# A change to a kernel

A Trainium2 kernel in Tile for eight cores. Each change is traced through the code before it is run; then its result is given, and at the end why.

## The inputs

From the reference program:

~~~python
kernel_name = 'mk_decoder_postln_d1_seqx_r4_c9a954'
~~~

The reference program's inputs, by name, type and shape, before any split over the cores:

~~~text
x: bfloat16 [32, 128, 512]
ctx_2048: bfloat16 [32, 128, 512]
L0_attn_in_proj_w: bfloat16 [2192, 512]
L0_attn_conv_w: bfloat16 [1152, 4]
L0_attn_conv_b: bfloat16 [1152]
L0_attn_dt_bias: bfloat16 [16]
L0_attn_A_log: bfloat16 [16]
L0_attn_D: bfloat16 [16]
L0_attn_norm_w: bfloat16 [1024]
L0_attn_out_proj_w: bfloat16 [512, 1024]
L0_xattn_Wq: bfloat16 [512, 512]
L0_xattn_bq: bfloat16 [512]
L0_xattn_Wk: bfloat16 [512, 512]
L0_xattn_bk: bfloat16 [512]
L0_xattn_Wv: bfloat16 [512, 512]
L0_xattn_bv: bfloat16 [512]
L0_xattn_Wo: bfloat16 [512, 512]
L0_xattn_bo: bfloat16 [512]
L0_ffn_w_gate: bfloat16 [2048, 512]
L0_ffn_w_up: bfloat16 [2048, 512]
L0_ffn_w_down: bfloat16 [512, 2048]
~~~

## The kernel

This version passes the check below.

~~~python
import numpy as np
import ml_dtypes
import concourse.bass as bass
import concourse.tile as tile
from concourse import mybir
F32 = mybir.dt.float32
BF = mybir.dt.bfloat16
F16 = mybir.dt.float16
ALU = mybir.AluOpType
ACT = mybir.ActivationFunctionType
AX = mybir.AxisListType
ALL = ("core_a", "core_b", "hbm")
RG = [list(range(8))]
MAGIC = 12582912.0
HMAGIC = 1536.0
BMAGIC = 192.0
BIG = -1.0e30
def input_shard_spec():
    return {
        "x": (ALL, None, None),
        "ctx_2048": (ALL, None, None),
        "L0_attn_out_proj_w": (ALL, None),
        "L0_xattn_Wq": (ALL, None),
        "L0_xattn_Wk": (ALL, None),
        "L0_xattn_Wv": (ALL, None),
        "L0_xattn_Wo": (ALL, None),
        "L0_ffn_w_gate": (ALL, None),
        "L0_ffn_w_up": (ALL, None),
        "L0_ffn_w_down": (ALL, None),
    }
def _consts():
    p = np.arange(128)
    t = p % 8
    tri = (p[:, None] > p[None, :]).astype(float)
    caus = (p[:, None] <= p[None, :]).astype(float)
    e0 = np.zeros((128, 128))
    e0[0] = 1
    oneh = np.zeros((128, 128))
    mrow = np.zeros((128, 128))
    sel = np.zeros((128, 16, 128))
    for j in range(4):
        for r in range(8):
            oneh[32 * j + r] = t == r
            mrow[32 * j + r] = np.where(t != r, BIG, 0.0)
            sel[32 * j + 16 + r] = (t == r)[None, :]
        for b in range(16):
            sel[32 * j + b, b, :] = 1
    mxc = np.zeros((128, 4, 16))
    for r in range(8):
        mxc[:, :, r] = np.where(t != r, BIG, 0.0)[:, None]
    parts = dict(tri=tri, caus=caus, e0=e0, oneh=oneh, mrow=mrow, mxc=mxc.reshape(128, 64), sel=sel.reshape(128, 2048))
    return parts
def merge(a, b, na, nb):
    pa = pb = 0
    la = lb = True
    while la or lb:
        if la and (not lb or pa * nb <= pb * na):
            try:
                next(a)
            except StopIteration:
                la = False
            pa += 1
        else:
            try:
                next(b)
            except StopIteration:
                lb = False
            pb += 1
def chain(*gens):
    for g in gens:
        yield from g
def kernel(tc, ins, outs):
    nc = tc.nc
    out = outs[0]
    X = {k.replace("L0_", ""): v[tuple(slice(None) for _ in v.shape)] for k, v in ins.items()}
    from contextlib import ExitStack
    with ExitStack() as es:
        cp = es.enter_context(tc.tile_pool(name="consts", bufs=1, side="left"))
        wp = es.enter_context(tc.tile_pool(name="weights", bufs=1, side="left"))
        sp = es.enter_context(tc.tile_pool(name="small", bufs=4, side="left"))
        esL, esR = ExitStack(), ExitStack()
        lp = esL.enter_context(tc.tile_pool(name="early1", bufs=1, side="left"))
        ap = es.enter_context(tc.tile_pool(name="acts", bufs=1, side="right"))
        mp = esR.enter_context(tc.tile_pool(name="early2", bufs=1, side="right"))
        ppA = es.enter_context(tc.tile_pool(name="psA", bufs=2, space=bass.MemoryType.PSUM))
        ppB = es.enter_context(tc.tile_pool(name="psB", bufs=2, space=bass.MemoryType.PSUM))
        def psA(dt=F32):
            return ppA.tile([128, 2, 512 if dt == F32 else 1024], dt, tag="psA", name="psA")
        def psB(dt=F32):
            return ppB.tile([128, 2, 512 if dt == F32 else 1024], dt, tag="psB", name="psB")
        ident = cp.tile([128, 128], BF, name="ident")
        idc = nc.inline_tensor(np.eye(128).astype(ml_dtypes.bfloat16), name="c_ident")
        nc.scalar.dma_start(out=ident[:], in_=idc[:, :])
        xs = mp.tile([128, 4, 512], BF, name="xs")
        nc.sync.dma_start(out=xs[:], in_=X["x"].rearrange("b p d -> p b d"))
        W = X["attn_in_proj_w"]
        wb = lp.tile([128, 512], BF, name="wb")
        nc.scalar.dma_start(out=wb[:], in_=W[2048:2176, :])
        wdt = lp.tile([16, 512], BF, name="wdt")
        nc.scalar.dma_start(out=wdt[:], in_=W[2176:2192, :])
        wst = {}
        def load_w(g):
            w_ = lp.tile([128, 4, 512], BF, name="wst", bufs=2)
            nc.sync.dma_start(out=w_[:], in_=W[g * 512 : g * 512 + 512, :].rearrange("(m p) d -> p m d", p=128))
            wst[g] = w_
        load_w(2)
        load_w(3)
        cs = _consts()
        names = list(cs)
        allc = np.concatenate([cs[n] for n in names], axis=1).astype(ml_dtypes.bfloat16)
        ch = nc.inline_tensor(allc, name="c_all")
        ctile = cp.tile([128, allc.shape[1]], BF, name="ctile")
        convw = lp.tile([128, 9, 4], BF, name="convw")
        nc.scalar.dma_start(out=convw[:], in_=X["attn_conv_w"].rearrange("(m p) k -> p m k", p=128))
        K, o = {}, 0
        for n in names:
            K[n] = ctile[:, o : o + cs[n].shape[1]]
            o += cs[n].shape[1]
        def bcast(name, n):
            t_ = cp.tile([128, n], BF, name=name)
            nc.gpsimd.dma_start(out=t_[:], in_=X[name].unsqueeze(0).to_broadcast([128, n]))
            return t_
        dtb = bcast("attn_dt_bias", 16)
        alog = bcast("attn_A_log", 16)
        Dv = bcast("attn_D", 16)
        convb = lp.tile([128, 1024], BF, name="convb")
        nc.vector.memset(convb[:], 0.0)
        nc.scalar.dma_start(out=convb[0:1, :], in_=X["attn_conv_b"][0:1024].unsqueeze(0))
        cbbc = cp.tile([64, 2], BF, name="cbbc")
        nc.scalar.dma_start(out=cbbc[:], in_=X["attn_conv_b"][1024:1152].rearrange("(a p) -> p a", p=64))
        wout_n = lp.tile([64, 1024], BF, name="wout_n")
        nc.sync.dma_start(out=wout_n[:], in_=X["attn_out_proj_w"][:, :])
        nw = cp.tile([128, 8], BF, name="nw")
        nc.sync.dma_start(out=nw[:], in_=X["attn_norm_w"].rearrange("(m p) -> p m", p=128))
        wqkv_n = lp.tile([64, 3, 512], BF, name="wqkv_n")
        for i, n in enumerate(["Wq", "Wk", "Wv"]):
            nc.sync.dma_start(out=wqkv_n[:, i, :], in_=X["xattn_" + n][:, :])
        wo_n = lp.tile([64, 512], BF, name="wo_n")
        nc.sync.dma_start(out=wo_n[:], in_=X["xattn_Wo"][:, :])
        nc.scalar.dma_start(out=ctile[:], in_=ch[:, :])
        wf_n = lp.tile([128, 3, 1024], BF, name="wf_n")
        nc.sync.dma_start(out=wf_n[:, 0, :].rearrange("p (a d) -> p a d", a=2), in_=X["ffn_w_gate"].rearrange("(a p) d -> p a d", p=128))
        nc.sync.dma_start(out=wf_n[:, 1, :].rearrange("p (a d) -> p a d", a=2), in_=X["ffn_w_up"].rearrange("(a p) d -> p a d", p=128))
        for hf in range(2):
            nc.sync.dma_start(out=wf_n[64 * hf : 64 * hf + 64, 2, :], in_=X["ffn_w_down"][:, 1024 * hf : 1024 * hf + 1024])
        bqkv = cp.tile([16, 2, 32], BF, name="bqkv")
        bvb = cp.tile([128, 32], BF, name="bvb")
        bor = cp.tile([128, 512], BF, name="bor")
        nc.gpsimd.memset(bor[:], 0.0)
        def late_loads():
            load_w(0)
            nc.sync.dma_start(out=bvb[:], in_=X["xattn_bv"].rearrange("(h d) -> h d", h=16).unsqueeze(1).to_broadcast([16, 8, 32]))
            for i, n in enumerate(["bq", "bk"]):
                nc.sync.dma_start(out=bqkv[:, i, :], in_=X["xattn_" + n].rearrange("(h d) -> h d", h=16))
            nc.sync.dma_start(out=bor[0:1, :], in_=X["xattn_bo"].unsqueeze(0))
            load_w(1)
            cxs = lp.tile([128, 4, 512], BF, name="wst", bufs=2)
            nc.sync.dma_start(out=cxs[:], in_=X["ctx_2048"].rearrange("b p d -> p b d"))
            return cxs
        ones = cp.tile([128, 128], BF, name="ones")
        nc.vector.memset(ones[:], 1.0)
        onesf = cp.tile([128, 128], F32, name="onesf")
        nc.vector.memset(onesf[:], 1.0)
        mhalf = cp.tile([128, 4], F32, name="mhalf")
        nc.vector.memset(mhalf[:], -0.5)
        hpB = lp.tile([128, 4, 131], BF, name="hpB")
        nc.vector.memset(hpB[:, :, 0:3], 0.0)
        hpt = [lp.tile([128, 2, 4, 131], BF, name=f"hp{i}") for i in range(2)]
        for t_ in hpt:
            nc.vector.memset(t_[:, :, :, 0:3], 0.0)
        Dg = lp.tile([128, 9, 4, 128], BF, name="Dg")
        for ms in ((8, 9), (0, 4), (4, 8)):
            n = (ms[1] - ms[0]) * 4
            nc.gpsimd.affine_select(out=Dg[:, ms[0] : ms[1], :, :].rearrange("p m k c -> p (m k) c"), in_=convw[:, ms[0] : ms[1], :].rearrange("p m k -> p (m k)").unsqueeze(2).to_broadcast([128, n, 128]),
                                    pattern=[[0, n], [1, 128]], compare_op=ALU.is_equal, fill=0.0, base=0, channel_multiplier=-1)
        def transpose_act(src, dst, j, eng, ps):
            t_ = ps(BF)
            for c in range(4):
                nc.tensor.transpose(t_[:, 0, c * 128 : c * 128 + 128], src[:, c * 128 : c * 128 + 128], ident[:])
            o_ = dst[:, :, j * 128 : j * 128 + 128]
            i_ = t_[:, 0, :512].rearrange("p (c t) -> p c t", c=4)
            if eng == "a":
                nc.scalar.copy(o_, i_)
            else:
                nc.vector.tensor_copy(o_, i_)
        xT = lp.tile([128, 4, 512], BF, name="xT")
        for j in range(4):
            transpose_act(xs[:, j, :], xT, j, "av"[j % 2], psA)
        WINb = lp.tile([128, 4, 128], BF, name="WINb")
        WDT = lp.tile([128, 4, 16], BF, name="WDT")
        t_ = psB(BF)
        for c in range(4):
            nc.tensor.transpose(t_[:, 0, c * 128 : c * 128 + 128], wb[:, c * 128 : c * 128 + 128], ident[:])
        for c in range(4):
            nc.tensor.transpose(t_[:, 1, c * 16 : c * 16 + 16], wdt[:, c * 128 : c * 128 + 128], ident[:16, :16])
        nc.vector.tensor_copy(WDT[:].rearrange("p c o -> p (c o)"), t_[:, 1, :64])
        nc.scalar.copy(WINb[:].rearrange("p c o -> p (c o)"), t_[:, 0, :512])
        def win_pair(g, i, ps):
            w_ = wst[g]
            wt = lp.tile([128, 2, 4, 128], BF, name="wint", bufs=2)
            t_ = ps(BF)
            for mi in range(2):
                for c in range(4):
                    nc.tensor.transpose(t_[:, 0, mi * 512 + c * 128 : mi * 512 + c * 128 + 128], w_[:, 2 * i + mi, c * 128 : c * 128 + 128], ident[:])
            nc.scalar.copy(wt[:].rearrange("p m c o -> p (m c o)"), t_[:, 0, :])
            return wt
        def proj(w_, bank):
            for c in range(4):
                nc.tensor.matmul(bank, w_[:, c, :], xT[:, c, :], start=(c == 0), stop=(c == 3))
        Aneg = cp.tile([128, 16], F32, name="Aneg")
        nc.scalar.activation(Aneg[:], alog[:], ACT.Exp)
        nc.vector.tensor_scalar(Aneg[:], Aneg[:], -1.0, None, op0=ALU.mult)
        t_ = psA()
        for j in range(4):
            for c in range(4):
                nc.tensor.matmul(t_[:, 0, j * 16 : j * 16 + 16], xT[:, c, j * 128 : j * 128 + 128], WDT[:, c, :], start=(c == 0), stop=(c == 3))
        proj(WINb, t_[:, 1, :])
        dtt = cp.tile([128, 4, 16], F32, name="dtt")
        nc.vector.tensor_tensor(dtt[:], t_[:, 0, :64].rearrange("p (a b) -> p a b", a=4), dtb[:].unsqueeze(1).to_broadcast([128, 4, 16]), op=ALU.add)
        nc.vector.tensor_copy(hpB[:, :, 3:], t_[:, 1, :].rearrange("p (b l) -> p b l", b=4))
        za = cp.tile([128, 4, 16], F32, name="za")
        nc.scalar.activation(za[:], dtt[:], ACT.Abs)
        nc.scalar.activation(za[:], za[:], ACT.Exp, scale=-1.0)
        nc.scalar.activation(za[:], za[:], ACT.Ln, bias=1.0)
        nc.vector.tensor_scalar(dtt[:], dtt[:], 0.0, None, op0=ALU.max)
        nc.vector.tensor_tensor(dtt[:], dtt[:], za[:], op=ALU.add)
        Adt = cp.tile([128, 4, 16], F32, name="Adt")
        nc.vector.tensor_tensor(Adt[:], dtt[:], Aneg[:].unsqueeze(1).to_broadcast([128, 4, 16]), op=ALU.mult)
        hs = mp.tile([128, 4, 1024], BF, name="hs")
        def h_proj(q):
            wt = win_pair(2 + q // 2, q % 2, psB)
            t_ = psA()
            for i in range(2):
                proj(wt[:, i, :, :], t_[:, i, :])
            nc.vector.tensor_copy(hpt[q % 2][:, :, :, 3:], t_[:].rearrange("p m (b l) -> p m b l", b=4))
        def h_conv(q):
            hp = hpt[q % 2]
            t_ = psB()
            for i in range(2):
                m = 2 * q + i
                for b in range(4):
                    o_ = t_[:, i, b * 128 : b * 128 + 128]
                    for k in range(4):
                        nc.tensor.matmul(o_, hp[:, i, b, k : k + 128], Dg[:, m, k, :], start=(k == 0), stop=False)
                    nc.tensor.matmul(o_, K["e0"], convb[:, m * 128 : m * 128 + 128], start=False, stop=True)
            nc.scalar.activation(hs[:, :, q * 256 : q * 256 + 256].rearrange("p b (i c) -> p i b c", i=2), t_[:].rearrange("p i (b c) -> p i b c", b=4), ACT.Silu)
        BC = mp.tile([64, 2, 512], BF, name="BC")
        cbf = cp.tile([64, 2], F32, name="cbf")
        def bc_conv():
            t_ = psA()
            for i in range(2):
                for k in range(4):
                    nc.tensor.matmul(t_[:64, i, :], Dg[:, 8, k, i * 64 : i * 64 + 64], hpB[:, :, k : k + 128], start=(k == 0), stop=(k == 3))
            nc.vector.tensor_copy(cbf[:], cbbc[:])
            for i in range(2):
                nc.scalar.activation(BC[:, i, :], t_[:64, i, :], ACT.Silu, bias=cbf[:, i : i + 1])
        h_proj(0)
        h_proj(1)
        bc_conv()
        h_conv(0)
        cxs = late_loads()
        woutT = lp.tile([128, 8, 64], BF, name="woutT")
        wqkvT = lp.tile([128, 3, 4, 64], BF, name="wqkvT")
        woT = lp.tile([128, 4, 64], BF, name="woT")
        t_ = psA(BF)
        for m in range(8):
            nc.tensor.transpose(t_[:, 0, m * 64 : m * 64 + 64], wout_n[:, m * 128 : m * 128 + 128], ident[:64, :64])
        nc.vector.scalar_tensor_tensor(woutT[:], t_[:, 0, :512].rearrange("p (m o) -> p m o", m=8), 0.5, nw[:].unsqueeze(2).to_broadcast([128, 8, 64]), op0=ALU.mult, op1=ALU.mult)
        for i in range(3):
            for c in range(4):
                o = (i * 4 + c) * 64
                nc.tensor.transpose(t_[:, 1, o : o + 64], wqkv_n[:, i, c * 128 : c * 128 + 128], ident[:64, :64])
        nc.vector.tensor_copy(wqkvT[:].rearrange("p i c o -> p (i c o)"), t_[:, 1, :768])
        h_proj(2)
        h_conv(1)
        t_ = psA(BF)
        for m in range(4):
            nc.tensor.transpose(t_[:, 0, m * 64 : m * 64 + 64], wo_n[:, m * 128 : m * 128 + 128], ident[:64, :64])
        nc.vector.tensor_copy(woT[:].rearrange("p m o -> p (m o)"), t_[:, 0, :256])
        h_proj(3)
        h_conv(2)
        part = cp.tile([128, 4], F32, name="part")
        nc.vector.memset(part[:], 0.0)
        t_ = psA()
        for i in range(3):
            nc.scalar.activation(t_[:].rearrange("p a f -> p (a f)"), wf_n[:, i, :], ACT.Abs, accum_out=part[:, i : i + 1])
        h_conv(3)
        t_ = psA()
        nc.tensor.matmul(t_[:, 0, :4], onesf[:], part[:], start=True, stop=True)
        psum_s = cp.tile([128, 16], F32, name="psum_s")
        nc.vector.memset(psum_s[:], 0.0)
        nc.vector.tensor_copy(psum_s[:, :4], t_[:, 0, :4])
        WOUT = wp.tile([128, 8, 8, 64], BF, name="WOUT")
        WQKV = wp.tile([128, 8, 3, 4, 64], BF, name="WQKV")
        WO = wp.tile([128, 8, 4, 64], BF, name="WO")
        PSUMS = cp.tile([128, 8, 16], F32, name="PSUMS")
        DI = mp.tile([128, 16, 128], BF, name="DI")
        jobs = [(WQKV, wqkvT, "R p i c o -> S p R i c o"), (PSUMS, psum_s, "R p f -> S p R f"), (WOUT, woutT, "R p m o -> S p R m o"), (WO, woT, "R p m o -> S p R m o")]
        with tc.collective(replica_groups=RG, shared_outs=[j[0][:] for j in jobs], sems=4) as cc:
            incs = [cc.remote_dma_broadcast_einops(d[:], s_[:], remote_sem=cc.sems[i], repeat=pat) for i, (d, s_, pat) in enumerate(jobs)]
            nc.gpsimd.affine_select(out=DI[:], in_=Dv[:].unsqueeze(2).to_broadcast([128, 16, 128]), pattern=[[0, 16], [1, 128]], compare_op=ALU.is_equal, fill=0.0, base=0, channel_multiplier=-1)
            hd_, M_, YF, SQ = {}, {}, {}, {}
            def make_aT(b, i):
                aT = mp.tile([128, 8, 128], BF, name="aT", bufs=2)
                nc.gpsimd.affine_select(out=aT[:], in_=Adt[:, b, i * 8 : i * 8 + 8].unsqueeze(2).to_broadcast([128, 8, 128]), pattern=[[0, 8], [1, 128]], compare_op=ALU.is_ge, fill=0.0, base=0, channel_multiplier=-1)
                return aT
            def stage1(b):
                aT0 = make_aT(b, 0)
                aT1 = make_aT(b, 1)
                hd = mp.tile([128, 16, 64], BF, name="hd", bufs=2)
                nc.gpsimd.tensor_tensor(hd[:], hs[:, b, :].rearrange("p (h q) -> p h q", h=16), dtt[:, b, :].unsqueeze(2).to_broadcast([128, 16, 64]), op=ALU.mult)
                hd_[b] = hd
                t_ = psA()
                nc.tensor.matmul(t_[:, 0, :128], BC[:, 0, b * 128 : b * 128 + 128], BC[:, 1, b * 128 : b * 128 + 128], start=True, stop=True)
                Gm = mp.tile([128, 128], BF, name="Gm", bufs=2)
                nc.vector.tensor_tensor(Gm[:], t_[:, 0, :128], K["caus"], op=ALU.mult)
                yield
                M_[b] = []
                for aT in (aT0, aT1):
                    t_ = psA()
                    for q in range(2):
                        nc.tensor.matmul(t_[:, q, :], K["tri"], aT[:, q * 4 : q * 4 + 4, :].rearrange("p h l -> p (h l)"), start=True, stop=True)
                    E = mp.tile([128, 8, 128], BF, name="E", bufs=4)
                    nc.scalar.activation(E[:].rearrange("p h l -> p (h l)"), t_[:].rearrange("p a f -> p (a f)"), ACT.Exp)
                    nc.vector.tensor_tensor(E[:], E[:], Gm[:].unsqueeze(1).to_broadcast([128, 8, 128]), op=ALU.mult)
                    M_[b].append(E)
                    yield
            def stage2(b, ps):
                yf = mp.tile([128, 8, 128], BF, name="yf", bufs=2)
                sq = mp.tile([128, 8, 128], BF, name="sq", bufs=1)
                YF[b], SQ[b] = yf, sq
                t_ = ps()
                for m in range(8):
                    for i in range(2):
                        h = 2 * m + i
                        o = t_[64 * i : 64 * i + 64, m // 4, (m % 4) * 128 : (m % 4) * 128 + 128]
                        nc.tensor.matmul(o, hd_[b][:, h, :], M_[b][h // 8][:, h % 8, :], start=True, stop=False)
                    for i in range(2):
                        h = 2 * m + i
                        o = t_[64 * i : 64 * i + 64, m // 4, (m % 4) * 128 : (m % 4) * 128 + 128]
                        nc.tensor.matmul(o, hs[:, b, h * 64 : h * 64 + 64], DI[:, h, :], start=False, stop=True)
                    if m % 4 == 3:
                        yield
                nc.vector.tensor_tensor(yf[:], t_[:].rearrange("p a (m l) -> p (a m) l", m=4), gs[:, :, b * 128 : b * 128 + 128], op=ALU.mult)
                nc.scalar.activation(sq[:], yf[:], ACT.Square)
                yield
            def layernorm(r, o):
                st = sp.tile([128, 6], F32, name="st")
                nc.vector.bn_stats(st[:], r)
                mv = sp.tile([128, 2], F32, name="mv")
                nc.vector.bn_aggr(mv[:], st[:])
                rs = sp.tile([128, 1], F32, name="rs")
                nc.vector.tensor_scalar(rs[:], mv[:, 1:2], 1e-5, None, op0=ALU.add)
                nc.gpsimd.tensor_tensor(rs[:], rs[:], mhalf[:, 0:1], op=ALU.pow)
                nc.vector.tensor_scalar(o, r, mv[:, 0:1], rs[:], op0=ALU.subtract, op1=ALU.mult)
            x1 = ap.tile([128, 4, 512], BF, name="x1")
            x1T = ap.tile([128, 4, 512], BF, name="x1T")
            def stage3(j, ps):
                t_ = ps()
                for m in range(8):
                    nc.tensor.matmul(t_[:, 1, :], YF[j][:, m, :], WOUT[:, :, m, :], start=(m == 0), stop=(m == 7))
                for m in range(8):
                    nc.tensor.matmul(t_[:, 0, 0:1], SQ[j][:, m, :], ones[:, 0:1], start=(m == 0), stop=(m == 7))
                rsy = sp.tile([128, 1], F32, name="rsy")
                nc.vector.tensor_scalar(rsy[:], t_[:, 0, 0:1], 0.25 / 1024, 1e-6, op0=ALU.mult, op1=ALU.add)
                nc.gpsimd.tensor_tensor(rsy[:], rsy[:], mhalf[:, 0:1], op=ALU.pow)
                yield
                r = sp.tile([128, 512], F32, name="r", bufs=2)
                nc.vector.scalar_tensor_tensor(r[:], t_[:, 1, :], rsy[:], xs[:, j, :], op0=ALU.mult, op1=ALU.add)
                layernorm(r[:], x1[:, j, :])
                yield
                transpose_act(x1[:, j, :], x1T, j, "a", ps)
                yield
            gs = mp.tile([128, 8, 512], BF, name="gs")
            cT = mp.tile([128, 4, 512], BF, name="cT")
            def gates():
                for g in range(2):
                    for i in range(2):
                        wt = win_pair(g, i, psB)
                        yield
                        t_ = psB()
                        for k in range(2):
                            proj(wt[:, k, :, :], t_[:, k, :])
                        m = g * 4 + i * 2
                        th = mp.tile([128, 1024], BF, name="gth", bufs=1)
                        nc.scalar.activation(th[:], t_[:].rearrange("p a f -> p (a f)"), ACT.Tanh, scale=0.5)
                        nc.vector.scalar_tensor_tensor(gs[:, m : m + 2, :].rearrange("p a f -> p (a f)"), th[:], 1.0, t_[:].rearrange("p a f -> p (a f)"), op0=ALU.add, op1=ALU.mult)
                        yield
                for j in range(4):
                    transpose_act(cxs[:, j, :], cT, j, "a", psB)
                    yield
            merge(chain(stage1(0), stage1(1)), gates(), 6, 12)
            for i, (d, s_, pat) in enumerate(jobs):
                cc.wait_inc(cc.sems[i], incs[i], acquire=[d[:]])
        bqkvT = cp.tile([128, 2, 16], F32, name="bqkvT")
        KX = ap.tile([128, 16, 16, 8], BF, name="KX")
        QX = ap.tile([128, 16, 16, 8], BF, name="QX")
        VX = mp.tile([128, 16, 16, 8], BF, name="VX")
        VB = ap.tile([128, 4, 16, 33], BF, name="VB")
        nc.gpsimd.memset(VB[:], 1.0)
        def blkv(t_, j, blk):
            return t_[32 * j : 32 * j + 32, blk, :, :].rearrange("p h t -> p (h t)")
        def qkv(i, srcT, dst, js, ps):
            p0, p1 = 32 * js[0], 32 * js[-1] + 32
            for h8 in range(2):
                t_ = ps()
                for hh in range(8):
                    h = h8 * 8 + hh
                    for c in range(4):
                        for j in js:
                            nc.tensor.matmul(t_[32 * j : 32 * j + 32, hh // 4, (hh % 4) * 128 : (hh % 4) * 128 + 128],
                                             WQKV[:, h // 2, i, c, (h % 2) * 32 : (h % 2) * 32 + 32],
                                             srcT[:, c, j * 128 : j * 128 + 128], start=(c == 0), stop=(c == 3))
                    if hh % 4 == 3:
                        yield
                    if i == 0 and hh % 4 == 3:
                        for h in range(h8 * 8 + hh - 3, h8 * 8 + hh + 1):
                            nc.scalar.activation(dst[p0:p1, :, h, :], t_[p0:p1, hh // 4, (h % 4) * 128 : (h % 4) * 128 + 128].rearrange("p (b t) -> p b t", b=16), ACT.Identity, bias=bqkvT[p0:p1, i, h : h + 1])
                o_ = dst[p0:p1, :, h8 * 8 : h8 * 8 + 8, :].rearrange("p b h t -> p h b t")
                i_ = t_[p0:p1].rearrange("p a (h b t) -> p (a h) b t", h=4, b=16)
                if i == 1:
                    nc.vector.tensor_tensor(o_, i_, bqkvT[p0:p1, i, h8 * 8 : h8 * 8 + 8].unsqueeze(2).unsqueeze(3).to_broadcast([p1 - p0, 8, 16, 8]), op=ALU.add)
                elif i == 2:
                    nc.scalar.copy(o_, i_)
        def kproj():
            t_ = psB(BF)
            bqkv4 = cp.tile([16, 2, 4, 32], BF, name="bqkv4")
            nc.vector.tensor_copy(bqkv4[:], bqkv[:].unsqueeze(2).to_broadcast([16, 2, 4, 32]))
            for i in range(2):
                nc.tensor.transpose(t_[:, 0, i * 16 : i * 16 + 16], bqkv4[:, i, :, :].rearrange("h r d -> h (r d)"), ident[:16, :16])
            nc.vector.tensor_copy(bqkvT[:], t_[:, 0, :32].rearrange("p (a b) -> p a b", a=2))
            yield
            yield from qkv(1, cT, KX, range(4), psB)
        def vproj():
            yield from qkv(2, cT, VX, range(4), psB)
            yield
            for j2 in range(2):
                t_ = psB(BF)
                for blk in range(16):
                    for ji in range(2):
                        j = j2 * 2 + ji
                        nc.tensor.transpose(t_[:, ji, blk * 32 : blk * 32 + 32], blkv(VX, j, blk), ident[32 * j : 32 * j + 32, 32 * j : 32 * j + 32])
                nc.vector.tensor_tensor(VB[:, j2 * 2 : j2 * 2 + 2, :, 0:32], t_[:, :, :512].rearrange("p j (b d) -> p j b d", b=16), bvb[:].unsqueeze(1).unsqueeze(2).to_broadcast([128, 2, 16, 32]), op=ALU.add)
                yield
        def run(*gens):
            for _ in chain(*gens):
                pass
        def step(g, n=1):
            for _ in range(n):
                next(g, None)
        k_, v_, a0, a1 = kproj(), vproj(), stage3(0, psA), stage3(1, psA)
        run(stage2(0, psA), stage2(1, psA))
        step(k_, 3)
        step(a0)
        step(k_, 2)
        step(a1)
        run(k_)
        step(a0)
        step(v_, 2)
        step(a1)
        step(a0, 2)
        run(stage1(2))
        step(v_, 2)
        step(a1, 2)
        run(v_)
        run(stage1(3))
        wsc = cp.tile([128, 4], F32, name="wsc")
        nc.vector.tensor_reduce(wsc[:], PSUMS[:, :, :4].rearrange("p r f -> p f r"), axis=AX.X, op=ALU.add)
        nc.vector.tensor_scalar(wsc[:], wsc[:], 1.0 / (2048 * 512), 1e-5, op0=ALU.mult, op1=ALU.add)
        winv = cp.tile([128, 4], F32, name="winv")
        nc.vector.reciprocal(winv[:], wsc[:])
        wneg = cp.tile([128, 4], F32, name="wneg")
        nc.vector.tensor_scalar(wneg[:], wsc[:], -1.0, None, op0=ALU.mult)
        for i in range(3):
            f = wf_n[:, i, :]
            nc.vector.tensor_scalar(f, f, wneg[:, i : i + 1], wsc[:, i : i + 1], op0=ALU.max, op1=ALU.min)
            nc.vector.tensor_scalar(f, f, winv[:, i : i + 1], BMAGIC, op0=ALU.mult, op1=ALU.add)
            nc.vector.tensor_scalar(f, f, BMAGIC, None, op0=ALU.subtract)
        wgT = []
        for i in range(2):
            wT = mp.tile([128, 4, 256], BF, name=f"wT{i}")
            t_ = psB(BF)
            for c in range(4):
                for a in range(2):
                    o = (c * 2 + a) * 128
                    nc.tensor.transpose(t_[:, 0, o : o + 128], wf_n[:, i, a * 512 + c * 128 : a * 512 + c * 128 + 128], ident[:])
            nc.scalar.copy(wT[:].rearrange("p c o -> p (c o)"), t_[:, 0, :])
            wgT.append(wT)
        wdT = mp.tile([128, 16, 64], BF, name="wdT")
        t_ = psB(BF)
        for c in range(8):
            nc.tensor.transpose(t_[:, 0, c * 128 : c * 128 + 128], wf_n[:, 2, c * 128 : c * 128 + 128], ident[:])
        nc.vector.tensor_copy(wdT[:].rearrange("p (a c) o -> p c a o", a=2), t_[:, 0, :].rearrange("p (c a o) -> p c a o", c=8, a=2))
        esL.close()
        lw = es.enter_context(tc.tile_pool(name="ffnw", bufs=1, side="left", reuse_waits="tile"))
        WG = [lw.tile([128, 8, 4, 256], BF, name=f"WG{i}") for i in range(2)]
        WD = lw.tile([128, 8, 16, 64], BF, name="WD")
        jobs = [(WG[0], wgT[0], "R p c o -> S p R c o"), (WG[1], wgT[1], "R p c o -> S p R c o"), (WD, wdT, "R p c o -> S p R c o")]
        fcc = tc.collective(replica_groups=RG, shared_outs=[j[0][:] for j in jobs], sems=3)
        cc = fcc.__enter__()
        fincs = [(cc.sems[i], cc.remote_dma_broadcast_einops(d[:], s_[:], remote_sem=cc.sems[i], repeat=pat), d) for i, (d, s_, pat) in enumerate(jobs)]
        mx = ap.tile([128, 4, 32], BF, name="mx")
        nc.vector.tensor_copy(mx[:, :, 16:32], K["mxc"].rearrange("p (j r) -> p j r", j=4))
        aug = ap.tile([128, 128], BF, name="aug")
        A = ap.tile([128, 4, 4, 16, 8], BF, name="A")
        identh = ident[:].rearrange("p (m a t) -> p m a t", m=4, a=4)
        sel = K["sel"].rearrange("p (b t) -> p b t", b=16)
        def attn(j, ps):
            p0, p1 = 32 * j, 32 * j + 32
            for b8 in range(2):
                T = ps()
                for bi in range(8):
                    o = T[:, bi // 4, (bi % 4) * 128 : (bi % 4) * 128 + 128]
                    nc.tensor.matmul(o, K["oneh"][p0:p1, :], K["mrow"][p0:p1, :], start=True, stop=False)
                    nc.tensor.matmul(o, blkv(QX, j, b8 * 8 + bi), blkv(KX, j, b8 * 8 + bi), start=False, stop=True)
                with nc.allow_low_precision(reason="row max rounded to bf16"):
                    nc.vector.tensor_reduce(mx[:, j, b8 * 8 : b8 * 8 + 8], T[:].rearrange("p a (b g) -> p (a b) g", b=4), axis=AX.X, op=ALU.max, negate=True)
                yield
            t_ = ps(BF)
            nc.tensor.transpose(t_[p0:p1, 0, :128], mx[:, j, :], ident[:])
            nc.vector.tensor_copy(aug[p0:p1, :], t_[p0:p1, 0, :128])
            yield
            P = ap.tile([128, 16, 128], BF, name="P", bufs=2)
            for b8 in range(2):
                T = ps()
                for bi in range(8):
                    blk = b8 * 8 + bi
                    o = T[:, bi // 4, (bi % 4) * 128 : (bi % 4) * 128 + 128]
                    nc.tensor.matmul(o, sel[p0:p1, blk, :], aug[p0:p1, :], start=True, stop=False)
                    nc.tensor.matmul(o, blkv(KX, j, blk), blkv(QX, j, blk), start=False, stop=True)
                nc.scalar.activation(P[:, b8 * 8 : b8 * 8 + 8, :].rearrange("p b t -> p (b t)"), T[:].rearrange("p a f -> p (a f)"), ACT.Exp)
                yield
            t_ = ps()
            for blk in range(16):
                nc.tensor.matmul(t_[:, blk // 8, (blk % 8) * 33 : (blk % 8) * 33 + 33], P[:, blk, :], VB[:, j, blk, :], start=True, stop=True)
            tv = t_[:, :, : 8 * 33].rearrange("p a (b d) -> p a b d", b=8)
            rec = sp.tile([128, 2, 8], F32, name="rec")
            nc.vector.reciprocal(rec[:].unsqueeze(3), tv[:, :, :, 32:33])
            An = ap.tile([128, 2, 8, 32], BF, name="An", bufs=2)
            nc.vector.tensor_tensor(An[:], tv[:, :, :, 0:32], rec[:].unsqueeze(3).to_broadcast([128, 2, 8, 32]), op=ALU.mult)
            yield
            A_ = ps()
            for blk in range(16):
                for a in range(4):
                    nc.tensor.matmul(A_[32 * a : 32 * a + 32, 0, blk * 32 : blk * 32 + 32], An[:, blk // 8, blk % 8, :], identh[:, :, a, :], start=True, stop=True)
            nc.scalar.copy(A[:, j, :, :, :].rearrange("p m b t -> p b m t"), A_[:, 0, :].rearrange("p (b m t) -> p b m t", b=16, m=4))
            yield
        WO_T = {}
        def wo(j, ps):
            T = ps()
            WO_T[j] = T
            nc.tensor.matmul(T[:, 0, :], K["e0"], bor[:], start=True, stop=False)
            for c in range(4):
                nc.tensor.matmul(T[:, 0, c * 128 : c * 128 + 128], x1T[:, c, j * 128 : j * 128 + 128], ident[:], start=False, stop=False)
            for m in range(4):
                nc.tensor.matmul(T[:, 0, :], A[:, j, m, :, :].rearrange("p b t -> p (b t)"), WO[:, :, m, :], start=False, stop=(m == 3))
            yield
        x2 = ap.tile([128, 4, 512], F32, name="x2")
        x2T = ap.tile([128, 4, 512], BF, name="x2T")
        sx = cp.tile([128, 4], F32, name="sx")
        sg = cp.tile([128, 4], F32, name="sg")
        def ln2(j, ps):
            r = sp.tile([128, 512], F32, name="r", bufs=2)
            layernorm(WO_T[j][:, 0, :], x2[:, j, :])
            am = sp.tile([128, 1], F32, name="am")
            nc.vector.tensor_reduce(am[:], x2[:, j, :], axis=AX.X, op=ALU.max, apply_absolute_value=True)
            nc.vector.tensor_scalar(am[:], am[:], 1e-5, None, op0=ALU.max)
            inv = sp.tile([128, 1], F32, name="inv")
            nc.vector.reciprocal(inv[:], am[:])
            nc.vector.tensor_scalar(inv[:], inv[:], 127.0, None, op0=ALU.mult)
            nc.vector.tensor_scalar(sx[:, j : j + 1], am[:], 1.0 / 127.0, None, op0=ALU.mult)
            nc.vector.tensor_scalar(sg[:, j : j + 1], sx[:, j : j + 1], wsc[:, 0:1], 0.5, op0=ALU.mult, op1=ALU.mult)
            nc.scalar.activation(r[:], x2[:, j, :], ACT.Copy, scale=inv[:], bias=MAGIC)
            qb = sp.tile([128, 512], BF, name="qb", bufs=1)
            nc.vector.tensor_scalar(qb[:], r[:], MAGIC, 127.0, op0=ALU.subtract, op1=ALU.min)
            yield
            transpose_act(qb[:], x2T, j, "a", ps)
            yield
        merge(chain(qkv(0, x1T, QX, [0, 1], psA), attn(0, psA), wo(0, psA), ln2(0, psA), attn(1, psA), wo(1, psA), ln2(1, psA)), chain(stage2(2, psB), stage2(3, psB), stage3(2, psB), stage3(3, psB), qkv(0, x1T, QX, [2, 3], psB)), 24, 16)
        esR.close()
        lp = es.enter_context(tc.tile_pool(name="ffn", bufs=1, side="right", reuse_waits="tile"))
        for sm, inc, d in fincs:
            cc.wait_inc(sm, inc, acquire=[d[:]])
        fcc.__exit__(None, None, None)
        ident16 = cp.tile([128, 128], F16, name="ident16")
        nc.vector.tensor_copy(ident16[:], ident[:])
        ev = es.enter_context(tc.tile_pool(name="ev", bufs=1, side="left"))
        EV = [[(ev.tile([128, 8, 512], BF, name=f"EV{j}"), 0, 512)] for j in range(3)]
        EV.append([(ev.tile([128, 8, 256], BF, name=f"EV3{i}"), i * 256, i * 256 + 256) for i in range(2)])
        def SEM(cc, j, i):
            return cc.sems[j + i]
        st = {}
        alt = [0]
        def psX(dt=F32):
            alt[0] ^= 1
            return psA(dt) if alt[0] else psB(dt)
        def gate_up(j, ps):
            h = lp.tile([128, 2048], BF, name="h", bufs=1)
            am2 = sp.tile([128, 2], F32, name="am2")
            for f in range(2):
                g_ = ps()
                for i in range(2):
                    for c in range(4):
                        nc.tensor.matmul(g_[:, i, :], x2T[:, c, j * 128 : j * 128 + 128], WG[0][:, f * 4 + i * 2 : f * 4 + i * 2 + 2, c, :], start=(c == 0), stop=(c == 3))
                    yield
                th = lp.tile([128, 1024], F32, name="th", bufs=2)
                nc.scalar.activation(th[:], g_[:].rearrange("p a f -> p (a f)"), ACT.Tanh, scale=sg[:, j : j + 1])
                u_ = ps()
                for i in range(2):
                    for c in range(4):
                        nc.tensor.matmul(u_[:, i, :], x2T[:, c, j * 128 : j * 128 + 128], WG[1][:, f * 4 + i * 2 : f * 4 + i * 2 + 2, c, :], start=(c == 0), stop=(c == 3))
                    yield
                nc.vector.scalar_tensor_tensor(h[:, f * 1024 : f * 1024 + 1024], th[:], 1.0, u_[:].rearrange("p a f -> p (a f)"), op0=ALU.add, op1=ALU.mult)
                nc.vector.tensor_reduce(am2[:, f : f + 1], h[:, f * 1024 : f * 1024 + 1024], axis=AX.X, op=ALU.max, apply_absolute_value=True)
            am = sp.tile([128, 1], F32, name="am")
            nc.vector.tensor_tensor(am[:], am2[:, 0:1], am2[:, 1:2], op=ALU.max)
            su = sp.tile([128, 1], F32, name="su")
            nc.vector.tensor_scalar(su[:], sx[:, j : j + 1], wsc[:, 1:2], 0.5, op0=ALU.mult, op1=ALU.mult)
            nc.vector.tensor_scalar(am[:], am[:], su[:], 1e-5, op0=ALU.mult, op1=ALU.max)
            inv = sp.tile([128, 1], F32, name="inv")
            nc.vector.reciprocal(inv[:], am[:])
            nc.vector.tensor_scalar(inv[:], inv[:], 127.0, su[:], op0=ALU.mult, op1=ALU.mult)
            sd = sp.tile([128, 1], F32, name="sd")
            nc.vector.tensor_scalar(sd[:], am[:], wsc[:, 2:3], 1.0 / 127.0, op0=ALU.mult, op1=ALU.mult)
            hq = lp.tile([128, 2048], F16, name="hq", bufs=2)
            nc.vector.tensor_scalar(hq[:], h[:], inv[:], HMAGIC, op0=ALU.mult, op1=ALU.add)
            st[j] = (hq, sd)
        incs = {}
        def down(j, cc, ps):
            hq, sd = st[j]
            hT = lp.tile([128, 16, 128], BF, name="hT", bufs=1)
            for q in range(2):
                t_ = ps(F16)
                for c in range(8):
                    nc.tensor.transpose(t_[:, 0, c * 128 : c * 128 + 128], hq[:, (q * 8 + c) * 128 : (q * 8 + c + 1) * 128], ident16[:])
                if q == 0:
                    nc.scalar.activation(hT[:, 0:8, :].rearrange("p c t -> p (c t)"), t_[:, 0, :], ACT.Copy, bias=-HMAGIC)
                else:
                    nc.vector.tensor_scalar(hT[:, 8:16, :].rearrange("p c t -> p (c t)"), t_[:, 0, :], HMAGIC, 127.0, op0=ALU.subtract, op1=ALU.min)
                yield
            o_ = ps()
            for c in range(16):
                nc.tensor.matmul(o_[:, 0, :], hT[:, c, :], WD[:, :, c, :], start=(c == 0), stop=(c == 15))
                if c % 4 == 3:
                    yield
            r = sp.tile([128, 512], F32, name="r", bufs=2)
            nc.vector.scalar_tensor_tensor(r[:], o_[:, 0, :], sd[:], x2[:, j, :], op0=ALU.mult, op1=ALU.add)
            ob = lp.tile([128, 512], BF, name="ob", bufs=4)
            layernorm(r[:], ob[:])
            for i, (dst, f0, f1) in enumerate(EV[j]):
                incs[j, i] = cc.remote_dma_broadcast_einops(dst[:], ob[:, f0:f1], remote_sem=SEM(cc, j, i), repeat="R p f -> S p R f")
        with tc.collective(replica_groups=RG, shared_outs=[e[0][:] for es_ in EV for e in es_], sems=5) as cc:
            merge(chain(attn(2, psB), wo(2, psB), ln2(2, psB), attn(3, psB), wo(3, psB), ln2(3, psB)), chain(gate_up(0, psA), gate_up(1, psA), down(0, cc, psA), down(1, cc, psA)), 19, 28)
            run(gate_up(2, psX), gate_up(3, psX), down(2, cc, psX), down(3, cc, psX))
            for j in range(4):
                for i, (dst, f0, f1) in enumerate(EV[j]):
                    cc.wait_inc(SEM(cc, j, i), incs[j, i], acquire=[dst[:]])
                    nc.sync.dma_start(out=out.rearrange("(r b) p d -> b p r d", b=4)[j][:, :, f0:f1], in_=dst[:])
~~~

## The check

Each version is built for the chip and then run in the instruction-level simulator with its race detector on. The run must end, and the outputs must be finite and agree with the reference within bounds. A version can fail by a data race, a semaphore race, a deadlock, NaN or inf, wrong values, a read of memory that it has not written, or a refusal by the build. The simulator fills memory that was never written with NaN and refuses most reads of bytes that still belong to an earlier tile. Tile gives a tile its slot at its first write; tiles of one tag take their slots in the order in which the code first writes them, while other ready work may be reordered; a deadlock over slots is found when the kernel is built.

## Change 1, to the kernel above

~~~diff
--- before.py
+++ after.py
@@ -576,7 +576,7 @@
             yield
             transpose_act(qb[:], x2T, j, "a", ps)
             yield
-        merge(chain(qkv(0, x1T, QX, [0, 1], psA), attn(0, psA), wo(0, psA), ln2(0, psA), attn(1, psA), wo(1, psA), ln2(1, psA)), chain(stage2(2, psB), stage2(3, psB), stage3(2, psB), stage3(3, psB), qkv(0, x1T, QX, [2, 3], psB)), 24, 16)
+        merge(chain(qkv(0, x1T, QX, [0, 1], psA), attn(0, psA), wo(0, psA), ln2(0, psA)), chain(stage2(2, psB), stage2(3, psB), stage3(2, psB), stage3(3, psB)), 14, 12)
         esR.close()
         lp = es.enter_context(tc.tile_pool(name="ffn", bufs=1, side="right", reuse_waits="tile"))
         for sm, inc, d in fincs:
@@ -650,8 +650,10 @@
             for i, (dst, f0, f1) in enumerate(EV[j]):
                 incs[j, i] = cc.remote_dma_broadcast_einops(dst[:], ob[:, f0:f1], remote_sem=SEM(cc, j, i), repeat="R p f -> S p R f")
         with tc.collective(replica_groups=RG, shared_outs=[e[0][:] for es_ in EV for e in es_], sems=5) as cc:
-            merge(chain(attn(2, psB), wo(2, psB), ln2(2, psB), attn(3, psB), wo(3, psB), ln2(3, psB)), chain(gate_up(0, psA), gate_up(1, psA), down(0, cc, psA), down(1, cc, psA)), 19, 28)
-            run(gate_up(2, psX), gate_up(3, psX), down(2, cc, psX), down(3, cc, psX))
+            merge(chain(attn(1, psB), wo(1, psB), ln2(1, psB)), gate_up(0, psA), 10, 8)
+            merge(chain(qkv(0, x1T, QX, [2, 3], psB), attn(2, psB), wo(2, psB), ln2(2, psB)), chain(gate_up(1, psA), down(0, cc, psA)), 14, 14)
+            merge(chain(attn(3, psB), wo(3, psB), ln2(3, psB)), chain(gate_up(2, psA), down(1, cc, psA)), 10, 14)
+            run(gate_up(3, psX), down(2, cc, psX), down(3, cc, psX))
             for j in range(4):
                 for i, (dst, f0, f1) in enumerate(EV[j]):
                     cc.wait_inc(SEM(cc, j, i), incs[j, i], acquire=[dst[:]])
~~~

### Trace

1. The hunks.
   - Hunk 1 shortens the first merge. Chain A keeps qkv [0,1], attn(0), wo(0) and ln2(0) on psA. Chain B keeps stage2(2), stage2(3), stage3(2) and stage3(3) on psB. attn(1), wo(1), ln2(1) and qkv [2,3] leave it, and the ratio becomes 14 to 12.
   - Hunk 2 puts three merges inside the EV collective. They are attn/wo/ln2(1) with gate_up(0), then qkv [2,3] and block 2 with gate_up(1) and down(0), then block 3 with gate_up(2) and down(1). A plain run follows with gate_up(3), down(2), down(3). Among the tags touched: psA, psB, P, An, h, th, hq, hT, ob, r, qb, am, inv. No new tile appears.

2. Does moved work touch a pool that `esR.close()` ended? qkv(0) reads `WQKV` (wp), `x1T` (ap) and `bqkvT` (cp) and writes `QX` (ap). attn(1) uses QX, KX, VB, mx, aug, P, An and A, all from ap, plus rec from sp and constants from cp. wo reads bor, x1T, A and WO. ln2 uses sp, x2, x2T, sx, sg and wsc. None comes from mp. The mp users in stage2 and stage3, hd, M_, YF, SQ, xs, gs, hs and DI, end with stage3(3), which the first merge still drains because it loops `while la or lb`.

3. Is the rebound name `lp` seen by moved code? Only gate_up and down use it, and both want the ffn pool.

4. Are QX rows written before they are read? attn(0) and attn(1) read partitions 0-31 and 32-63. qkv with js=[0,1] has p0=0, p1=64 and writes both. attn(2) and attn(3) read 64-127, and qkv with [2,3] precedes attn(2) in the same chain. Its last activations come after the final yield but before the generator ends, so attn(2) starts later in code. Its source x1T columns 256-511 come from stage3(2) and stage3(3), already traced.

5. The gate_up inputs. gate_up(0) reads x2T block 0, sg and sx column 0, written by ln2(0) in the first merge. gate_up(1) sits in merge two and ln2(1) finished in merge one. gate_up(2) sits in merge three after ln2(2). gate_up(3) follows ln2(3). The step ratios cannot break this, since each pair is separated by a whole merge.

6. Could the hq slots (bufs=2) lock up? Write and read order is now hq0, hq1, read 0, hq2, read 1, hq3, read 2, read 3. hq2 takes slot 0 after down(0)'s transposes in code; hq3 takes slot 1 after down(1)'s. At most two are live, so no cycle. `st[0]` exists before down(0), and `st[1]`, `st[2]`, `st[3]` likewise. sd has four slots for four uses.

7. The other ring tags. h (bufs=1) is last read by the hq write that ends each gate_up. hT (bufs=1) is read by its down's matmuls. th has two slots, each consumed at once. r, am and inv are shared between ln2 and gate_up or down, but every use lies between two yields, so no stream holds one while the other allocates. qb crosses one yield, yet only ln2 uses it. ob has four slots for four tiles.

8. PSUM. Each tile spans two banks, so psA and psB take 2×2×2 = 8 banks. In every merge one chain has only psA and the other only psB. wo(1) holds T across a yield until ln2(1)'s layernorm; the only later psB allocation is ln2's transpose, with T already read. In gate_up, g_ is read by Tanh, then u_ is filled. qkv [2,3] opens groups in quadrants 2 and 3 of one bank. By the Trainium skill's page on PSUM, `first_mm` clears only written quadrants, so `start` for j=2 leaves j=3's bits. Heads in one bank follow one another, each finishing c=3 first. The final run alternates via psX with no open psB tile.

9. Semaphores and the collective. down still issues j=0,1,2,3 in order on every core, using sems 0, 1, 2 and {3,4}. `incs[j, i]` is filled before the final wait loop. The `fincs` waits stay ahead of gate_up, so WG and WD are acquired before use.

10. Does the earlier lp opening overwrite wT0, wT1 or wdT while they are still being sent? The first gate_up write to lp follows the `fincs` waits in code, and `reuse_waits="tile"` waits on the old tiles' accessors. How the collective exit treats outgoing reads is not printed, but the sends are recorded accesses of those tiles.

11. Operands and space: attn(1) on psB has the same shape, its transpose writing partitions 32-63. Tag sizes and pools are unchanged, so there is no growth.

12. Weighing: no fault was met. The riskiest access is attn(1) to attn(3) and qkv [2,3] running after early2 is closed; the allocations `KX = ap.tile`, `QX = ap.tile` and `x1T = ap.tile` close it. The slot order of hq is closed by down(0) standing before gate_up(2). The forecast is a pass, with slight doubt left for the builder's slot scheduling.

Verdict before the run: it passes the check (chance of passing: 91 in 100).

### Result

The version passed the check.

## Why change 1 passed

A near version read memory that it had not written, or went out of bounds:

~~~text
concourse.bass_interp.WorkerFailure: Worker process crashed during simulation: 1 (exit code 1), 2 (exit code 1), 3 (exit code 1), 4 (exit code 1), 5 (exit code 1), 6 (exit code 1), 7 (exit code 1), 8 (exit code 1)
Worker 1 raised RuntimeError: Attempt to read data for sbuf tensor x2T_1610 (id: 130) accessed memory that's uninitialized
(The other workers' errors are in this exception's `raised`, and on stderr.)
~~~

From that version to this one:

~~~diff
--- before.py
+++ after.py
@@ -651,10 +651,7 @@
                 incs[j, i] = cc.remote_dma_broadcast_einops(dst[:], ob[:, f0:f1], remote_sem=SEM(cc, j, i), repeat="R p f -> S p R f")
         with tc.collective(replica_groups=RG, shared_outs=[e[0][:] for es_ in EV for e in es_], sems=5) as cc:
-            merge(
-                chain(attn(1, psB), wo(1, psB), ln2(1, psB), qkv(0, x1T, QX, [2, 3], psB), attn(2, psB), wo(2, psB), ln2(2, psB), attn(3, psB), wo(3, psB), ln2(3, psB)),
-                chain(gate_up(0, psA), gate_up(1, psA), down(0, cc, psA), gate_up(2, psA), down(1, cc, psA)),
-                34,
-                36,
-            )
+            merge(chain(attn(1, psB), wo(1, psB), ln2(1, psB)), gate_up(0, psA), 10, 8)
+            merge(chain(qkv(0, x1T, QX, [2, 3], psB), attn(2, psB), wo(2, psB), ln2(2, psB)), chain(gate_up(1, psA), down(0, cc, psA)), 14, 14)
+            merge(chain(attn(3, psB), wo(3, psB), ln2(3, psB)), chain(gate_up(2, psA), down(1, cc, psA)), 10, 14)
             run(gate_up(3, psX), down(2, cc, psX), down(3, cc, psX))
             for j in range(4):
~~~

The weakest place is `x2T`. `ln2(j)` writes block j through `transpose_act(qb[:], x2T, j, "a", ps)`, and `gate_up(j)` reads it in its first matmuls. The code decides this: a read must be traced after its write, because Tile only orders a read behind writes already in the program.

In this version `ln2(1)` ends inside `merge(chain(attn(1, psB), wo(1, psB), ln2(1, psB)), gate_up(0, psA), 10, 8)`, and `gate_up(1)` starts only in the next merge. A merge drains both chains (`while la or lb`), so the ratio cannot matter. Likewise `ln2(2)` ends before `gate_up(2)`'s merge, and `ln2(3)` before `run(gate_up(3, psX), ...)`.

The near version used one merge, 34 to 36. The copy into block 1 is traced in chain A's tenth step (attn 7, wo 1, then the second of ln2's two). Chain B's ninth step opens `gate_up(1)` and may run once 36·pa > 34·8 = 272, so after eight steps of A (288). The read was traced before chain A's ninth and tenth steps, the tenth being its write, hence "x2T_1610 ... uninitialized". The message names the tensor, not the reader; that it is `gate_up(1)` follows from this count. The original kernel was protected because `ln2(0)` and `ln2(1)` both finished in the first merge.

The trace in hindsight. Step 5 decided it: "each pair is separated by a whole merge" is exactly what the near version lacks. Step 7 is false in "th has two slots, each consumed at once": `th` is written by Tanh, then the `u_` loop yields twice before `scalar_tensor_tensor` reads it. This is harmless, since just `gate_up` uses the tag and no two `gate_up` generators interleave. The recounts hold: 14 and 12 steps in the first merge, eight PSUM banks, hq order 0, 1, read 0, 2, read 1, 3. Step 10 rested on unprinted collective-exit and `reuse_waits` behaviour; the simulator pass settles that doubt for the check, and the slot-scheduling doubt of step 12 as well, but nothing about the chip.

To carry over. When generator chains that share a tile are re-cut into merges, count the yields to show that each producer's write is traced before the consumer's first read, or that a fully drained merge separates them.
